# A change to a kernel

A Trainium2 kernel in raw Bass. Each change is traced through the code before it is run; then its result is given, and at the end why.

## The inputs

The reference program's inputs, by name, type and shape:

~~~text
r_x: float32 [1024, 2048]
ids: int32 [1024, 4]
tbl_0: float32 [1000, 4]
tbl_1: float32 [1000000, 4]
tbl_2: float32 [1000, 4]
tbl_3: float32 [1000000, 4]
W_top1: float32 [2560, 512]
b_top1: float32 [512]
W_top2: float32 [512, 256]
b_top2: float32 [256]
W_top3: float32 [256, 1]
L0_rec_er_W1: float32 [2048, 2048]
L0_rec_er_b1: float32 [2048]
L0_rec_er_g1: float32 [2048]
L0_rec_er_be1: float32 [2048]
L0_rec_er_W2: float32 [2048, 2048]
L0_rec_er_b2: float32 [2048]
L0_rec_ei_W1: float32 [2048, 2048]
L0_rec_ei_b1: float32 [2048]
L0_rec_ei_g1: float32 [2048]
L0_rec_ei_be1: float32 [2048]
L0_rec_ei_W2: float32 [2048, 2048]
L0_rec_ei_b2: float32 [2048]
L0_rec_Wq_r: float32 [512, 512]
L0_rec_bq_r: float32 [512]
L0_rec_Wq_i: float32 [512, 512]
L0_rec_bq_i: float32 [512]
L0_rec_Wk_r: float32 [512, 512]
L0_rec_bk_r: float32 [512]
L0_rec_Wk_i: float32 [512, 512]
L0_rec_bk_i: float32 [512]
L0_rec_Wv_r: float32 [512, 512]
L0_rec_bv_r: float32 [512]
L0_rec_Wv_i: float32 [512, 512]
L0_rec_bv_i: float32 [512]
L0_rec_Wo_r: float32 [512, 512]
L0_rec_bo_r: float32 [512]
L0_rec_Wo_i: float32 [512, 512]
L0_rec_bo_i: float32 [512]
L0_rec_int_Wr: float32 [4, 512, 512]
L0_rec_int_Wi: float32 [4, 512, 512]
L0_rec_meas_Mr: float32 [512, 512]
L0_rec_meas_Mi: float32 [512, 512]
L0_rec_post_W: float32 [512, 512]
L0_rec_post_b: float32 [512]
L0_rec_post_g: float32 [512]
L0_rec_post_be: float32 [512]
~~~

## The kernel

This version passes the check below. Parts that the changes do not touch are left out, as marked.

~~~python
# ... lines 1 to 4 stand in the diff
F32R = mybir.dt.float32r
BF16 = mybir.dt.bfloat16
I32 = mybir.dt.int32
U32 = mybir.dt.uint32
ACT = mybir.ActivationFunctionType
ALU = mybir.AluOpType
AX_X = mybir.AxisListType.X
P = 128
B = 1024
IN = 2048
D = 512
NT = 4
H = 8
HD = D // H
BANK = 512
KT = IN // P
DK = D // P
GROUP = 4
CB = 128
CHUNKS = B // CB
# ... lines 25 to 30 stand in the diff
    def sb(self, name, shape, dt=F32):
        return self.ctx.enter_context(self.nc.sbuf_tensor(self.prefix + name, shape, dt))
    def psum(self, name, shape):
        return self.ctx.enter_context(self.nc.psum_tensor(self.prefix + name, shape, F32))
    def sem(self, name):
        return self.ctx.enter_context(self.nc.semaphore(self.prefix + name))
QR, QI, KR, KI, VR, VI = range(6)
# ... lines 38 to 41 left out
M2, M4, M5, M3, M6, M1, M7 = range(7)
# ... lines 43 to 47 left out
ORDER = 2 * ((M6, M2, M4, M5, M3, M1, M7),) + 2 * ((M2, M4, M5, M3, M6, M1, M7),)
# ... lines 49 to 55 stand in the diff
    HALF = B // 2
    QUARTER = B // 4
    TILES = 4 * KH
    SLOTS = 4
    AHEAD = 3
    X_JOBS = 4 * KH
    MEANS_AT = M3
    W_TOP_AT = ((2, M1), (3, M4), (3, M3), (3, M1))
# ... lines 64 to 70 stand in the diff
        w_lo = m_.sb("w_lo", [P, RING, 2 * HALF], F32R)
        x_sum = m_.sb("x_sum", [P, 2, HALF])
        x_hi = m_.sb("x_hi", [P, RING, HALF], F32R)
        x_lo = m_.sb("x_lo", [P, RING, HALF], F32R)
        square = m_.sb("square", [P, 2, HALF])
        stats = m_.sb("stats", [P, 2, 2, B])
        bias = m_.sb("bias", [P, MATS * KT])
        ln_g = m_.sb("ln_g", [P, 2 * KT])
        ln_b = m_.sb("ln_b", [P, 2 * KT])
        mean_w = m_.sb("mean_w", [P, P])
        top_hi = m_.sb("top_hi", [P, 2, D], F32R)
        top_lo = m_.sb("top_lo", [P, 2, D], F32R)
        acc = m_.psum("acc", [P, 8, BANK])
        consts_in = m_.sem("consts_in")
        w_in = [m_.sem(f"w_in{i}") for i in range(PAIRS)]
# ... lines 86 to 94 left out
        bank_free = m_.sem("bank_free")
# ... lines 96 to 98 left out
        squared = m_.sem("squared")
        summed = m_.sem("summed")
        stored = [m_.sem(f"stored{i}") for i in range(3)]
# ... lines 102 to 107 left out
        pool_set = m_.sem("pool_set")
        gathered = m_.sem("gathered")
        top_in = [m_.sem(f"top_in{i}") for i in range(2)]
# ... lines 111 to 117 stand in the diff
            return m, ORDER[m][p], k
# ... lines 119 to 183 left out
        def top_tile(u):
# ... lines 185 to 190 stand in the diff
            return 8 + 8 * number(m, p) + t + 1
        def final_count(m, name, t):
            return freed(m, FINAL_OF[name], t)
        def copied(m, p, t):
# ... lines 195 to 202 stand in the diff
                    sp.wait_ge(w_ready, s - PAIRS + 1)
                sp.dma_start(pair(s, 0), io["w_enc"][m, W_OF[p][0][0] - 1, KH * (W_OF[p][0][1] - 1) + k]
                             ).then_inc(w_in[(s + 1) % PAIRS], 16)
                if len(W_OF[p]) > 1:
                    sp.dma_start(pair(s, 1), io["w_enc"][m, W_OF[p][2][0] - 1, KH * (W_OF[p][2][1] - 1) + k]
                                 ).then_inc(w_in[(s + 1) % PAIRS], 16)
            for s in range(PAIRS):
                load(s)
            sp.dma_start(bias[:, :], io["b_enc"]).then_inc(consts_in, 16)
# ... lines 212 to 221 stand in the diff
# ... lines 222 to 234 left out
            def store(m, name):
                oh, j = {C21: (2, 1), C12: (1, 2), C22: (2, 2), C11: (1, 1)}[name]
# ... lines 237 to 243 stand in the diff
# ... lines 244 to 295 left out
            pool.wait_ge(stored[1], 32 * MATS)
            pool.wait_ge(stored[2], 32 * MATS)
# ... lines 298 to 305 stand in the diff
# ... lines 306 to 320 left out
            def copy(m, p, t):
# ... lines 322 to 341 left out
                elif p == M5:
                    act.wait_ge(stored[0], 64 * m + 32)
# ... lines 344 to 357 stand in the diff
                               bias=ln_b[:, e * KT + f:e * KT + f + 1]).then_inc(gelu_done, 1)
# ... lines 359 to 369 left out
            for s in range(STEPS):
                m, p, k = at(s)
# ... lines 372 to 378 stand in the diff
# ... lines 379 to 384 left out
                if h_at(s - 1):
# ... lines 386 to 393 stand in the diff
                    dve.wait_ge(w_in[(s + 1) % PAIRS], landed(s))
# ... lines 395 to 417 left out
            def add(m, p, t):
# ... lines 419 to 425 stand in the diff
                    into(1, bank_free, freed(m, M6, t), bank_free, ALU.subtract)
# ... lines 427 to 447 left out
            def add_stats(m, name, t):
                q = TILES * m + KH * name + t
                half = cols(1 if name in (C21, C11) else 2)
# ... lines 451 to 457 stand in the diff
# ... lines 458 to 494 left out
            for s in range(STEPS):
# ... lines 496 to 503 left out
                for tile in stats_at(s):
# ... lines 505 to 511 stand in the diff
# ... lines 512 to 518 left out
                for u in tops_at(s - 1):
# ... lines 520 to 527 stand in the diff
                for k in range(KH):
# ... lines 529 to 543 left out
                    if k < KH - 1:
# ... lines 545 to 551 stand in the diff
# ... lines 552 to 554 left out
            for m in range(MATS):
                for p in ORDER[m]:
# ... lines 557 to 563 stand in the diff
    W_TILES = 6 * DK
    START = len(ATT_START)
    EARLY = 8
    with ExitStack() as ctx:
# ... lines 568 to 572 left out
# ... lines 573 to 579 stand in the diff
        peak = m.sb("peak", [P, H * BLK])
# ... lines 581 to 590 stand in the diff
# ... lines 591 to 593 left out
        bank_free = [m.sem(f"bank_free{i}") for i in range(4)]
        scores_done = m.sem("scores_done")
        squared = m.sem("squared")
# ... lines 597 to 605 left out
# ... lines 606 to 614 stand in the diff
# ... lines 615 to 633 left out
        def in_tokens(t):
# ... lines 635 to 646 stand in the diff
# ... lines 647 to 660 left out
# ... lines 661 to 668 stand in the diff
# ... lines 669 to 674 left out
            for odd in range(2):
                for blk in range(BLK):
                    sp.dma_start(stage[odd * HD:(odd + 1) * HD, 0:DK, blk * P:(blk + 1) * P],
                                 out[0, blk, 0:HD, odd::2, :]).then_inc(once_in, 16)
            sp.dma_start(stage[:, DK:2 * DK, :], io["w_o"][0]
# ... lines 680 to 696 stand in the diff
                    act.wait_ge(tile_in[i % 4], 16 * (i // 4 - 1))
                act.activation(kept((w_hi, s_hi), i), raw(i), ACT.Identity).then_inc(hi_done, 1)
# ... lines 699 to 722 left out
            def square(c, mt):
# ... lines 724 to 726 left out
                act.activation(sq[:, mt % 2, :, :, :].rearrange("p x r t -> p (x r t)"), ps[:, 4 + mt, :],
# ... lines 728 to 734 stand in the diff
# ... lines 735 to 759 left out
# ... lines 760 to 776 stand in the diff
# ... lines 777 to 875 left out
# ... lines 876 to 883 stand in the diff
# ... lines 884 to 927 left out
            def mix(c, blk):
# ... lines 929 to 931 left out
                elif blk >= 2:
                    pe.wait_ge(mixed_out, BLK * c + blk - 1)
                pe.wait_ge(bank_free[blk], 6 * c + 7)
# ... lines 935 to 941 stand in the diff
# ... lines 942 to 956 left out
                for blk in range(BLK):
                    mix(c, blk)
# ... lines 959 to 965 stand in the diff
        m = Mem(nc, ctx, "out_")
# ... lines 967 to 969 left out
        x_hi = m.sb("x_hi", [P, 2, DK, TOK], F32R)
# ... lines 971 to 979 stand in the diff
        hi_done = m.sem("hi_done")
        split_done = m.sem("split_done")
        ready = m.sem("ready")
        free = m.sem("free")
        stored = [m.sem(f"stored{i}") for i in range(2)]
# ... lines 985 to 991 stand in the diff
            return START if isinstance(c, int) and c == 0 else START + 2 * (c - 1) + r + 1
        def pieces(r):
# ... lines 994 to 1002 stand in the diff
                        sp.dma_start(to[odd * HD:(odd + 1) * HD, :, blk * P:(blk + 1) * P],
                                     src[c, blk, r * HD:(r + 1) * HD, odd::2, :]).then_inc(landed, 16)
# ... lines 1005 to 1009 left out
            def load_int(c):
                for i in range(2):
                    sp.wait_ge(int_split, 2 * c + i + 1)
# ... lines 1013 to 1024 stand in the diff
# ... lines 1025 to 1042 left out
            sp.dma_start(top[:, 1, :, :].bitcast(F32), scratch["top_w"][0].rearrange("s p d -> p s d")
                         ).then_inc(next_in, 16)
# ... lines 1045 to 1055 stand in the diff
            def evacuate(c, r):
                act.wait_ge(stored[r], 16 * (c + 1))
                for mt in range(DK):
                    act.wait_ge(ready, 8 * c + 4 * r + mt + 1)
                    act.activation(out_st[:, r, :, mt, :].rearrange("p n (g b) -> p n g b", b=QB),
                                   ps[:, 4 * r + mt, :].rearrange("p (g n b) -> p n g b", n=NT, b=QB),
                                   ACT.Identity, bias=bias[:, r, mt:mt + 1]).then_inc(free, 1)
            for r in range(2):
                if r:
                    act.wait_ge(second_in, 16 * 9)
                for raw, hi, lo, kt in pieces(r):
                    act.activation(hi[:, r, kt, :], raw[:, kt, :], ACT.Identity).then_inc(hi_done, 1)
            with act.Fori(0, CHUNKS - 1) as c:
                for r in range(2):
                    evacuate(c, r)
# ... lines 1071 to 1078 stand in the diff
                                  ALU.subtract).then_inc(split_done, 1)
            def split_int(c, i):
                tile = (slice(None), bass.ds(2 * c + i, 1), slice(None), slice(None))
                staged = int_stage[:, i:i + 1, :, :]
                dve.wait_ge(int_in[i], 16 * c + 16)
                dve.tensor_scalar(int_w["hi"][tile], staged, 1.0, None, ALU.mult).then_inc(int_hi, 1)
                dve.wait_ge(int_hi, 2 * c + i + 1)
                dve.tensor_tensor(int_w["lo"][tile], staged, int_w["hi"][tile].bitcast(F32),
                                  ALU.subtract).then_inc(int_split, 1)
            dve.sem_inc(int_split, 2)
            for r in range(2):
                for i, (raw, hi, lo, kt) in enumerate(pieces(r)):
# ... lines 1091 to 1096 stand in the diff
                for r in range(2):
                    split_x(c, r)
                    split_int(c, r)
# ... lines 1100 to 1107 stand in the diff
                    if not start:
                        pe.wait_ge(split_done, place(c, r))
                    for mt in range(DK):
                        pe.wait_ge(free, 8 * c + 4 * r + mt + 1)
                        for kt in range(DK):
                            if start and mt == 0:
                                pe.wait_ge(split_done, 2 * DK * r + 2 * kt + 2)
                            hi = w_hi[:, r, kt, mt * P:(mt + 1) * P]
                            lo = w_lo[:, r, kt, mt * P:(mt + 1) * P]
                            pe.matmul(ps[:, 4 * r + mt, :], hi, x_hi[:, r, kt, :], start=kt == 0, stop=False)
                            pe.matmul(ps[:, 4 * r + mt, :], hi, x_lo[:, r, kt, :], start=False, stop=False)
                            last = pe.matmul(ps[:, 4 * r + mt, :], lo, x_hi[:, r, kt, :], start=False,
                                             stop=kt == DK - 1)
                        last.then_inc(ready, 1)
# ... lines 1122 to 1128 stand in the diff
    W_LOADS = 4
    TILES = NT * CHUNKS
    TINY = 1e-36
    ZERO_SQ = 1.0201e-36
    with ExitStack() as ctx:
# ... lines 1134 to 1146 left out
        ps = m.psum("ps", [P, 8, BANK])
# ... lines 1148 to 1151 left out
        HALF, HC = B // 2, CHUNKS // 2
# ... lines 1153 to 1157 left out
        amp = m.sb("amp", [P, DK, HALF])
# ... lines 1159 to 1161 left out
        w_split = m.sem("w_split")
        a_split = m.sem("a_split")
        neg_done = m.sem("neg_done")
        ready = m.sem("ready")
        free = m.sem("free")
# ... lines 1167 to 1183 left out
        sup_scaled = m.sem("sup_scaled")
        stored = m.sem("stored")
        half_in = m.sem("half_in")
# ... lines 1187 to 1192 left out
        amp_sq = m.sem("amp_sq")
        amp_stored = m.sem("amp_stored")
        top_in = m.sem("top_in")
# ... lines 1196 to 1202 stand in the diff
            return [(a, b, all(b not in q for q in PAIRS[:p])) for a, b in (PAIRS[p], PAIRS[p][::-1])]
# ... lines 1204 to 1216 left out
# ... lines 1217 to 1224 stand in the diff
# ... lines 1225 to 1233 left out
                sp.dma_start(stage[:, t % 2, :, :], io["w_head"][t]).then_inc(tile_in[t % 2], 16)
# ... lines 1235 to 1284 left out
            sp.dma_start(stage[:, 1, :, :], dst[HC + 1]).then_inc(half_in, 16)
# ... lines 1286 to 1299 stand in the diff
            pool.wait_ge(quarter_set, 2)
            nc.gpsimd.tensor_tensor(strength[:, :].rearrange("p (c x) -> p c x", c=CHUNKS),
                                    strength[:, :].rearrange("p (c x) -> p c x", c=CHUNKS),
                                    quarter[:, :].unsqueeze(1).broadcast_to([P, CHUNKS, NT * NT]),
                                    ALU.mult).then_inc(quarter_set, 1)
            def load_top(c, n):
                pool.wait_ge(top_used, NT * c + n)
                half, row = c // 4, (c % 4) * NT + n
                pool.dma_start(top[:, 0, :, :].bitcast(F32),
                             scratch["top_x"][row, :, :, half * HALF:(half + 1) * HALF].rearrange("s p b -> p s b")
                             ).then_inc(top_in, 16)
                pool.dma_start(top[:, 1, :, :].bitcast(F32), scratch["top_w"][row].rearrange("s p d -> p s d")
                             ).then_inc(top_in, 16)
            for c in range(CHUNKS):
# ... lines 1314 to 1321 stand in the diff
                act.wait_ge(tile_in[n % 2], 16 * (2 * c + n // 2 + 1 + (0 if early else W_LOADS // 2)))
# ... lines 1323 to 1386 left out
            def chunk(c):
# ... lines 1388 to 1423 left out
                if not last(c):
# ... lines 1425 to 1429 left out
# ... lines 1430 to 1438 stand in the diff
# ... lines 1439 to 1457 left out
# ... lines 1458 to 1465 stand in the diff
# ... lines 1466 to 1618 left out
# ... lines 1619 to 1626 stand in the diff
                    return int_w["hi"][:, t, kt % 2, :], int_w["lo"][:, t, kt % 2, :]
# ... lines 1628 to 1640 left out
            def chunk(c):
                for n in range(NT):
# ... lines 1643 to 1649 left out
                    for comp, outs in ((RE, ((R, 0), (I, 1))), (IM, ((I, 0),)), (NEG, ((R, 1),))):
                        if comp == NEG:
                            pe.wait_ge(neg_done, NT * c + n + 1)
                        for kt in range(DK):
# ... lines 1654 to 1658 left out
                            for out, part in outs:
                                wh, wl = weights(n, part, kt)
                                pe.matmul(out, hi, wh, start=comp == RE and kt == 0, stop=False)
# ... lines 1662 to 1667 stand in the diff
# ... lines 1668 to 1683 left out
            for mt in range(DK):
# ... lines 1685 to 1687 left out
                for bank, wt, comp, begin in ((real, 0, RE, True), (imag, 0, IM, True), (imag, M_TILES, RE, False),
# ... lines 1689 to 1694 left out
                    for kt in range(DK):
# ... lines 1696 to 1700 left out
# ... lines 1701 to 1707 stand in the diff
    MEAS_R, MEAS_I, POST, TOP1, TOP2, W_TILES = 0, 4, 8, 12, 16, 18
    W_LOADS = W_TILES // 2
# ... lines 1710 to 1720 stand in the diff
        c_hi = m.sb("c_hi", [P, DK, HALF], F32R)
# ... lines 1722 to 1724 left out
        sums = m.sb("sums", [P, 2, HALF])
# ... lines 1726 to 1733 stand in the diff
        w_hi_done = m.sem("w_hi_done")
        w_split = m.sem("w_split")
        top_x_in = m.sem("top_x_in")
        mean_set = m.sem("mean_set")
        amp_in = m.sem("amp_in")
# ... lines 1739 to 1744 left out
        amp_sq = m.sem("amp_sq")
# ... lines 1746 to 1762 left out
# ... lines 1763 to 1769 stand in the diff
# ... lines 1770 to 1773 left out
        def lo_of(hb, what):
# ... lines 1775 to 1792 stand in the diff
            load_top_x(1, top_x_in)
            for hb in range(2):
# ... lines 1795 to 1810 stand in the diff
                act.activation(w_hi[:, w:w + 2, :], w_stage[:, i % 2, :, :], ACT.Identity).then_inc(w_hi_done, 1)
# ... lines 1812 to 1896 left out
# ... lines 1897 to 1904 stand in the diff
                dve.tensor_tensor(w_lo[:, w:w + 2, :], w_stage[:, i % 2, :, :],
# ... lines 1906 to 1980 left out
# ... lines 1981 to 1988 stand in the diff
# ... lines 1989 to 2043 left out
            def top_3(hb):
                pe.wait_ge(top2_out, 2 * hb + 2)
                for mt in range(2):
# ... lines 2047 to 2053 stand in the diff
            measure(0, range(4))
# ... lines 2055 to 2061 left out
            top_3(0)
# ... lines 2063 to 2068 stand in the diff
        "top_x": nc.dram_tensor("top_x", (KT, 2, P, B), F32).ap(),
        "top_w": nc.dram_tensor("top_w", (KT, 2, P, D), F32).ap(),
        "top": nc.dram_tensor("top", (DK, P, B), F32).ap(),
        "mixed": nc.dram_tensor("mixed", (CHUNKS, NT, P, H, P), F32).ap(),
        "attn": nc.dram_tensor("attn", (CHUNKS, 2, NT, P, DK * CB), F32).ap(),
        "amp": nc.dram_tensor("amp", (DK, P, B // 2), F32).ap(),
        "sup": nc.dram_tensor("sup", (CHUNKS, P, 2, D), F32).ap(),
    }
    with ExitStack() as ctx:
        m = Mem(nc, ctx, "keep_")
        keep = {
# ... lines 2080 to 2097 stand in the diff
    from concourse.bass_utils import run_bass_kernel_spmd as run
# ... lines 2099 to 2107 left out
    int_w = np.stack([v["int_Wr"], v["int_Wi"]], axis=1).transpose(0, 1, 3, 2)
# ... lines 2109 to 2133 left out
    io = {name: nc.dram_tensor(name, a.shape, mybir.dt.from_np(a.dtype), kind="ExternalInput").ap()
          for name, a in arrays.items()}
# ... lines 2136 to 2140 left out
~~~

## The check

Each version is built for the chip and then run in the instruction-level simulator with its race detector on. The run must end, and the outputs must be finite and agree with the reference within bounds. A version can fail by a data race, a semaphore race, a deadlock, NaN or inf, wrong values, a read of memory that it has not written, or a refusal by the build. The simulator fills memory that was never written with NaN and refuses most reads of bytes that still belong to an earlier tile.

## Change 1, to the kernel above

~~~diff
--- before.py
+++ after.py
@@ -1,4 +1,6 @@
 from contextlib import ExitStack
+from dataclasses import dataclass
+from typing import Callable
 import concourse.bass as bass
 from concourse import mybir
 F32 = mybir.dt.float32
@@ -25,6 +27,14 @@
 TOK = CB * NT
 LN_EPS = 1e-5
 EPS = 1e-8
+@dataclass
+class Stage:
+    on_sync: Callable
+    on_gpsimd: Callable
+    on_scalar: Callable
+    on_vector: Callable
+    on_tensor: Callable
+    sems: dict
 class Mem:
     def __init__(self, nc, ctx, prefix):
         self.nc, self.ctx, self.prefix = nc, ctx, prefix
@@ -49,7 +59,7 @@
 C21, C22, C12, C11 = range(4)
 FINAL = {M4: C21, M3: C12, M1: C22, M7: C11}
 FINAL_OF = {C21: M4, C12: M3, C22: M1, C11: M7}
-def encoders(nc, io, scratch, keep):
+def encoders(nc, io, scratch, keep, late):
     MATS, PRODS, KH = 4, 7, KT // 2
     STEPS = MATS * PRODS * KH
     RING, PAIRS = 4, 3
@@ -64,7 +74,8 @@
     with ExitStack() as ctx:
         m_ = Mem(nc, ctx, "enc_")
         raw = m_.sb("raw", [P, 4, KH, HALF])
-        c_buf = m_.sb("c_buf", [P, 3, KH, HALF])
+        c_buf = m_.sb("c_buf", [P, 2, KH, HALF])
+        c_late = late[:, :, :]
         w_carried = keep["carry"][:, :, :].rearrange("p (s a h) b -> p s a (h b)", s=2, a=2)
         w_more = m_.sb("w_more", [P, 2, HALF * 2])
         w_hi = m_.sb("w_hi", [P, RING, 2 * HALF], F32R)
@@ -111,7 +122,6 @@
         top_hi_done = m_.sem("top_hi_done")
         top_split = m_.sem("top_split")
         top_stored = [m_.sem(f"top_stored{i}") for i in range(2)]
-        block = ctx.enter_context(nc.Block())
         pre = scratch["pre"]
         def at(s):
             m, p, k = s // (PRODS * KH), s // KH % PRODS, s % KH
@@ -185,6 +195,8 @@
             return ((1, 1), (1, 2), (2, 1), (2, 2))[u // KH], u % KH
         def top_raw(u):
             return x_tile(*top_tile(u)) if u < X_JOBS else top_lo[:, u % 2, :].bitcast(F32)
+        def c_tiles(buf, tiles):
+            return c_late[:, tiles, :] if buf == 2 else c_buf[:, buf, tiles, :]
         def c_of(name):
             return {C21: 0, C12: 0, C22: 1, C11: 2}[name]
         def freed(m, p, t):
@@ -195,8 +207,7 @@
             return 24 * m + 8 * (M2, M4, M5).index(p) + t + 1
         def stat_count(m, name):
             return 64 * m + 16 * (name + 1)
-        @block.sync
-        def _(sp):
+        def on_sync(sp):
             def load(s):
                 m, p, k = at(s)
                 if s >= PAIRS:
@@ -212,10 +223,12 @@
             sp.dma_start(ln_g[:, :], io["ln_g"]).then_inc(consts_in, 16)
             sp.dma_start(ln_b[:, :], io["ln_b"]).then_inc(consts_in, 16)
             sp.dma_start(keep["top_bias"][:, :], io["b_top"]).then_inc(consts_in, 16)
+            sp.dma_start(keep["qk_bias"][:, :, :], io["b_qk"]).then_inc(consts_in, 16)
+            sp.dma_start(keep["v_bias"][:, :], io["b_v"]).then_inc(consts_in, 16)
+            sp.dma_start(keep["o_bias"][:, :, :], io["b_o"]).then_inc(consts_in, 16)
             for s in range(PAIRS, STEPS):
                 load(s)
-        @block.gpsimd
-        def _(pool):
+        def on_gpsimd(pool):
             def load_x(n):
                 (i, j), k = x_at(n)
                 if n >= SLOTS:
@@ -237,7 +250,7 @@
                 for part in range(2):
                     pool.wait_ge(bank_free, final_count(m, name, 4 * part + 3))
                     pool.dma_start(pre[4 * m + 2 * (oh - 1) + part, :, :, cols(j)].rearrange("m p b -> p m b"),
-                                   c_buf[:, c_of(name), 4 * part:4 * part + 4, :]).then_inc(stored[c_of(name)], 16)
+                                   c_tiles(c_of(name), slice(4 * part, 4 * part + 4))).then_inc(stored[c_of(name)], 16)
             def load_top(u):
                 pool.wait_ge(top_stored[u % 2], 32 * (u // 2))
                 pool.dma_start(top_lo[:, u % 2, :].bitcast(F32), io["w_top"][u - X_JOBS]).then_inc(top_in[u % 2], 16)
@@ -298,8 +311,7 @@
             pool.wait_ge(gathered, 16 * (1 + NT * CHUNKS + 8))
             for i in range(2):
                 pool.wait_ge(top_stored[i], 32 * (X_JOBS + KT) // 2)
-        @block.scalar
-        def _(act):
+        def on_scalar(act):
             def split_w(s):
                 p = at(s)[1]
                 if s >= RING:
@@ -344,14 +356,14 @@
                     if m < 2:
                         act.wait_ge(summed, stat_count(m, C21))
                 at_bias = KT * m + t + (KH if p == M2 else 0)
-                act.activation(c_buf[:, 2 if p == M4 else 0, t, :], acc[:, t, :], ACT.Identity,
+                act.activation(c_tiles(2 if p == M4 else 0, t), acc[:, t, :], ACT.Identity,
                                bias=bias[:, at_bias:at_bias + 1]).then_inc(act_free, 1)
             def square_tile(m, name, t):
                 q = TILES * m + KH * name + t
                 act.wait_ge(bank_free, final_count(m, name, t))
                 if q >= 2:
                     act.wait_ge(summed, 2 * (q - 2) + 2)
-                act.activation(square[:, q % 2, :], c_buf[:, c_of(name), t, :], ACT.Square).then_inc(squared, 1)
+                act.activation(square[:, q % 2, :], c_tiles(c_of(name), t), ACT.Square).then_inc(squared, 1)
             def gelu(e, n, ij, k, f):
                 act.wait_ge(norm_done, TILES * e + n + 1)
                 act.activation(x_tile(ij, k), x_tile(ij, k), ACT.Gelu, scale=ln_g[:, e * KT + f:e * KT + f + 1],
@@ -372,7 +384,7 @@
                 split_w(s)
                 split_x(s)
                 if s == KH + 1:
-                    act.wait_ge(consts_in, 64)
+                    act.wait_ge(consts_in, 112)
                 if k == 1 and s >= KH:
                     over, ended, _ = at(s - KH)
                     if ended in (M2, M4, M5) or (ended == M6 and over < 2):
@@ -386,8 +398,7 @@
                     gelu(*h_at(s - 1))
                 for u in tops_at(s):
                     split_top(u)
-        @block.vector
-        def _(dve):
+        def on_vector(dve):
             def sum_w(s):
                 op = W_OF[at(s)[1]]
                 if len(op) > 1:
@@ -419,7 +430,7 @@
                 dve.wait_ge(bank_ready, 8 * number(m, p) + t + 1)
                 def into(buf, since, landed_in, count, op=ALU.add):
                     dve.wait_ge(since, landed_in)
-                    dve.tensor_tensor(c_buf[:, buf, t, :], c_buf[:, buf, t, :], acc[:, t, :], op).then_inc(count, 1)
+                    dve.tensor_tensor(c_tiles(buf, t), c_tiles(buf, t), acc[:, t, :], op).then_inc(count, 1)
                 if p in (M2, M4, M5):
                     dve.wait_ge(act_free, copied(m, p, t))
                 if p == M2 and m < 2:
@@ -451,7 +462,7 @@
                 dve.wait_ge(bank_free, final_count(m, name, t))
                 if q % TILES >= 1:
                     dve.wait_ge(summed, 2 * q - 1)
-                dve.tensor_tensor(stats[:, m, 0, half], stats[:, m, 0, half], c_buf[:, c_of(name), t, :],
+                dve.tensor_tensor(stats[:, m, 0, half], stats[:, m, 0, half], c_tiles(c_of(name), t),
                                   ALU.add).then_inc(summed, 1)
                 dve.wait_ge(squared, q + 1)
                 if q % TILES >= 1:
@@ -505,7 +516,7 @@
                     add_stats(*tile)
                 if k == 1 and s >= KH:
                     if s == KH + 1:
-                        dve.wait_ge(consts_in, 64)
+                        dve.wait_ge(consts_in, 112)
                     over, ended, _ = at(s - KH)
                     if ended != M6 or over >= 2:
                         for t in range(KH):
@@ -520,8 +531,7 @@
                     split_top(u)
             for t in range(KH):
                 add(MATS - 1, M7, t)
-        @block.tensor
-        def _(pe):
+        def on_tensor(pe):
             def product(m, p):
                 done = number(m, p)
                 means = m in (1, 2) and p == MEANS_AT
@@ -545,7 +555,7 @@
                         last.then_inc(step_used, 1)
             def means(e):
                 done = number(1 + e, MEANS_AT)
-                pe.wait_ge(pool_set, 1)
+                pe.wait_ge(pool_set, 3)
                 pe.wait_ge(summed, 64 * (e + 1))
                 pe.wait_ge(bank_free, 8 * done + 4)
                 for i in range(2):
@@ -557,7 +567,14 @@
                     if m in (1, 2) and p == MEANS_AT:
                         means(m - 1)
                     product(m, p)
-def attention(nc, io, scratch, keep):
+        return Stage(on_sync, on_gpsimd, on_scalar, on_vector, on_tensor, {
+            "finished": (bank_free, 8 + 8 * MATS * PRODS),
+            "carried": (gathered, 16 * (1 + NT * CHUNKS + 8)),
+            "ident": (pool_set, 3),
+            "low_half_stored": ((stored[0], 64 * MATS), (stored[1], 32 * MATS)),
+            "high_half_stored": (stored[2], 32 * MATS),
+            "top_stored": tuple((sem, 32 * (X_JOBS + KT) // 2) for sem in top_stored)})
+def attention(nc, io, scratch, keep, late, encoded):
     BLK = TOK // P
     QUAD = 32
     QB = QUAD // NT
@@ -573,7 +590,8 @@
         s_lo = m.sb("s_lo", [P, 2, DK, TOK], F32R)
         q = m.sb("q", [P, 2, 2, TOK])
         kk = m.sb("kk", [P, 2, 2, 2, TOK])
-        val = m.sb("val", [P, BLK, H, 2, HD])
+        val_early = late[:, 4:8, :].rearrange("p t b -> p (t b)").rearrange("p (k h r d) -> p k h r d", k=2, h=H, r=2)
+        val_own = m.sb("val", [P, 2, H, 2, HD])
         sq = m.sb("sq", [P, 2, 2 * BLK, 2, QUAD])
         mask = m.sb("mask", [P, QB])
         prob = m.sb("prob", [P, H, BLK, NT])
@@ -581,10 +599,10 @@
         total = m.sb("total", [P, H * BLK])
         wide = sq[:, :, :, :, :].rearrange("p s x r t -> p (s x r) t")
         wide_t = m.sb("wide_t", [P, H, BLK, P])
-        out_st = m.sb("out_st", [P, 2, H, P])
-        qk_bias = m.sb("qk_bias", [P, 4, DK])
+        out_st = late[:, 0:4, :].rearrange("p t b -> p (t b)").rearrange("p (s h n) -> p s h n", s=2, h=H)
+        qk_bias = keep["qk_bias"]
         neg_bias = m.sb("neg_bias", [P, DK])
-        v_bias = m.sb("v_bias", [P, H])
+        v_bias = keep["v_bias"]
         ps = m.psum("ps", [P, 8, BANK])
         once_in = m.sem("once_in")
         tile_in = [m.sem(f"tile_in{i}") for i in range(4)]
@@ -606,9 +624,10 @@
         mixed_out = m.sem("mixed_out")
         stored = [m.sem(f"stored{i}") for i in range(2)]
         set_up = m.sem("set_up")
-        block = ctx.enter_context(nc.Block())
         s_src = scratch["pre"]
         out = scratch["mixed"]
+        def val(blk):
+            return val_own[:, blk, :, :, :] if blk < 2 else val_early[:, blk - 2, :, :, :]
         def place(*tile):
             return ATT_START.index(tile)
         def order(c, mt, j):
@@ -635,12 +654,9 @@
             return t.rearrange("p (n g b) -> p g n b", n=NT, b=QB)
         def tokens(t):
             return t.rearrange("p (g n b) -> p g n b", n=NT, b=QB)
-        @block.sync
-        def _(sp):
+        def on_sync(sp):
             sp.sem_inc(stored[0], 16)
             sp.sem_inc(stored[1], 16)
-            sp.dma_start(qk_bias[:, :, :], io["b_qk"]).then_inc(once_in, 16)
-            sp.dma_start(v_bias[:, :], io["b_v"]).then_inc(once_in, 16)
             def load_start(i):
                 kind, a, b = ATT_START[i]
                 sp.wait_ge(split_done, i - 3 if i >= EARLY + 4 else i - EARLY + 1)
@@ -661,8 +677,11 @@
             def store(c, blk):
                 sp.wait_ge(mixed_out, BLK * c + blk + 1)
                 sp.dma_start(out[c, blk], out_st[:, blk % 2, :, :]).then_inc(stored[blk % 2], 16)
+            for sem, count in encoded.sems["low_half_stored"]:
+                sp.wait_ge(sem, count)
             for i in range(EARLY, START):
                 load_start(i)
+            sp.wait_ge(*encoded.sems["high_half_stored"])
             with sp.Fori(0, CHUNKS - 1) as c:
                 load(c + 1, range(0, 6))
                 store(c, 0)
@@ -680,17 +699,16 @@
                          ).then_inc(once_in, 16)
             for blk in range(BLK):
                 store(CHUNKS - 1, blk)
-            for i in range(2):
-                sp.wait_ge(stored[i], 16 * (1 + CHUNKS * BLK // 2))
-            sp.wait_ge(once_in, 32 + 16 * (2 * BLK + 1))
-        @block.gpsimd
-        def _(pool):
+        def on_gpsimd(pool):
+            pool.wait_ge(*encoded.sems["finished"])
             nc.gpsimd.memset(wide_t[:, :, :, :], 0.0).then_inc(set_up, 1)
-        @block.scalar
-        def _(act):
+        def on_scalar(act):
             act.sem_inc(bank_free[QI], 1)
             act.sem_inc(bank_free[KI], 1)
-            act.wait_ge(once_in, 32)
+            act.wait_ge(*encoded.sems["finished"])
+            act.wait_ge(*encoded.sems["carried"])
+            for sem, count in encoded.sems["low_half_stored"] + encoded.sems["top_stored"]:
+                act.wait_ge(sem, count)
             act.activation(neg_bias[:, :], qk_bias[:, KI, :], ACT.Identity, scale=-1.0).then_inc(set_up, 1)
             def split_start(i):
                 if i >= EARLY:
@@ -728,7 +746,7 @@
                                ACT.Square).then_inc(squared, 1)
             def evacuate_v(c, v):
                 act.wait_ge(gemm_ready, 24 * c + 16 + v + 1)
-                act.activation(val[:, v % BLK, :, v // BLK, :], ps[:, v % 4, :].rearrange("p (h d) -> p h d", h=H),
+                act.activation(val(v % BLK)[:, :, v // BLK, :], ps[:, v % 4, :].rearrange("p (h d) -> p h d", h=H),
                                ACT.Copy).then_inc(bank_free[v % 4], 1)
             def split_range(mt):
                 for i in {1: range(16, 20), 2: range(20, 24), 3: range(24, START)}[mt]:
@@ -760,17 +778,20 @@
             for i in range(2 * EARLY):
                 split_start(i)
             act.wait_ge(set_up, 3)
+            act.wait_ge(*encoded.sems["high_half_stored"])
             chunk(0, False)
             with act.Fori(1, CHUNKS - 1) as c:
                 chunk(c, False)
             chunk(CHUNKS - 1, True)
-        @block.vector
-        def _(dve):
+        def on_vector(dve):
             dve.sem_inc(bank_free[QR], 1)
             dve.sem_inc(bank_free[KR], 1)
+            dve.wait_ge(*encoded.sems["finished"])
+            dve.wait_ge(*encoded.sems["ident"])
+            for sem, count in encoded.sems["low_half_stored"] + encoded.sems["top_stored"]:
+                dve.wait_ge(sem, count)
             dve.tensor_reduce(mask[:, :], keep["ident"][:, :].rearrange("p (g b) -> p b g", b=QB), AX_X,
                               ALU.add).then_inc(set_up, 1)
-            dve.wait_ge(once_in, 32)
             def split_start(i):
                 dve.wait_ge(hi_done, i + 1)
                 dve.tensor_tensor(kept((w_lo, s_lo), i), raw(i), kept((w_hi, s_hi), i).bitcast(F32),
@@ -876,8 +897,7 @@
             with dve.Fori(1, CHUNKS - 1) as c:
                 chunk(c, False)
             chunk(CHUNKS - 1, True)
-        @block.tensor
-        def _(pe):
+        def on_tensor(pe):
             def project(c, mt, parts=(QR, QI, KR, KI)):
                 for j in parts:
                     pe.wait_ge(bank_free[j], 6 * c + mt + 1)
@@ -935,7 +955,7 @@
                 pair = 4 + 2 * (blk % 2)
                 for h in range(H):
                     last = pe.matmul(ps[:, pair + h // 4, (h % 4) * P:(h % 4 + 1) * P],
-                                     val[:, blk, h, :, :].rearrange("p r d -> p (r d)"), wide_t[:, h, blk, :],
+                                     val(blk)[:, h, :, :].rearrange("p r d -> p (r d)"), wide_t[:, h, blk, :],
                                      start=True, stop=True)
                 last.then_inc(mixed, 1)
             def chunk(c):
@@ -959,7 +979,11 @@
             chunk(0)
             with pe.Fori(1, CHUNKS) as c:
                 chunk(c)
-def out_proj(nc, io, scratch, keep, int_w, top):
+        return Stage(on_sync, on_gpsimd, on_scalar, on_vector, on_tensor, {
+            "finished": (mixed_out, BLK * CHUNKS),
+            "carried": (once_in, 16 * (2 * BLK + 1)),
+            "stored": tuple((sem, 16 * (1 + CHUNKS * BLK // 2)) for sem in stored)})
+def out_proj(nc, io, scratch, keep, int_w, top, attended):
     AHEAD = 6
     QB = 32 // NT
     with ExitStack() as ctx:
@@ -971,9 +995,8 @@
         x_lo = m.sb("x_lo", [P, 2, DK, TOK], F32R)
         out_st = m.sb("out_st", [P, 2, NT, DK, CB])
         int_stage = m.sb("int_stage", [P, 2, 2, D])
-        bias = m.sb("bias", [P, 2, DK])
+        bias = keep["o_bias"]
         ps = m.psum("ps", [P, 8, BANK])
-        bias_in = m.sem("bias_in")
         tile_in = [m.sem(f"tile_in{i}") for i in range(2)]
         second_in = m.sem("second_in")
         next_in = m.sem("next_in")
@@ -985,7 +1008,6 @@
         int_in = [m.sem(f"int_in{i}") for i in range(2)]
         int_hi = m.sem("int_hi")
         int_split = m.sem("int_split")
-        block = ctx.enter_context(nc.Block())
         src, dst = scratch["mixed"], scratch["attn"]
         START = 4 * DK
         def place(c, r):
@@ -994,9 +1016,7 @@
             w_raw = stage[:, 1, :, :] if r == 0 else out_st[:, 1, :, :, :].rearrange("p n k b -> p n (k b)")
             x_raw = stage[:, 0, :, :] if r == 0 else int_stage[:, :, :, :].rearrange("p i k d -> p (i k) d")
             return [piece for kt in range(DK) for piece in ((w_raw, w_hi, w_lo, kt), (x_raw, x_hi, x_lo, kt))]
-        @block.sync
-        def _(sp):
-            sp.dma_start(bias[:, :, :], io["b_o"]).then_inc(bias_in, 16)
+        def on_sync(sp):
             def load_x(c, r, to, landed):
                 for odd in range(2):
                     for blk in range(NT):
@@ -1013,12 +1033,15 @@
                     sp.dma_start(int_stage[:, i, :, :], io["w_int"][2 * c + i]).then_inc(int_in[i], 16)
             sp.sem_inc(stored[0], 16)
             sp.sem_inc(stored[1], 16)
+            sp.wait_ge(*attended.sems["finished"])
             sp.dma_start(out_st[:, 1, :, :, :].rearrange("p n k b -> p n (k b)"), io["w_o"][1]).then_inc(second_in, 16)
             load_x(0, 1, pieces(1)[1][0], second_in)
             sp.wait_ge(split_done, 2 * DK)
             for r in range(2):
                 load_x(1, r, stage[:, r, :, :], tile_in[r])
             sp.wait_ge(split_done, START)
+            for sem, count in attended.sems["stored"]:
+                sp.wait_ge(sem, count)
             load_int(0)
             store(0)
             with sp.Fori(1, AHEAD) as c:
@@ -1045,11 +1068,12 @@
             store(CHUNKS - 1)
             for r in range(2):
                 sp.wait_ge(stored[r], 16 * (CHUNKS + 1))
-            sp.wait_ge(next_in, 64)
-        @block.scalar
-        def _(act):
+        def on_gpsimd(pool):
+            pass
+        def on_scalar(act):
             act.sem_inc(free, 8)
-            act.wait_ge(bias_in, 16)
+            act.wait_ge(*attended.sems["finished"])
+            act.wait_ge(*attended.sems["carried"])
             def split_x(c, r):
                 act.wait_ge(tile_in[r], 128 * c)
                 act.activation(x_hi[:, r, :, :], stage[:, r, :, :], ACT.Identity).then_inc(hi_done, 1)
@@ -1071,8 +1095,7 @@
                     split_x(c + 1, r)
             for r in range(2):
                 evacuate(CHUNKS - 1, r)
-        @block.vector
-        def _(dve):
+        def on_vector(dve):
             def split_x(c, r):
                 dve.wait_ge(hi_done, place(c, r))
                 dve.tensor_tensor(x_lo[:, r, :, :], stage[:, r, :, :], x_hi[:, r, :, :].bitcast(F32),
@@ -1091,6 +1114,8 @@
                     dve.wait_ge(hi_done, 2 * DK * r + i + 1)
                     dve.tensor_tensor(lo[:, r, kt, :], raw[:, kt, :], hi[:, r, kt, :].bitcast(F32),
                                       ALU.subtract).then_inc(split_done, 1)
+            for sem, count in attended.sems["stored"]:
+                dve.wait_ge(sem, count)
             for r in range(2):
                 split_int(0, r)
             with dve.Fori(1, AHEAD) as c:
@@ -1100,8 +1125,7 @@
             for c in range(AHEAD, CHUNKS):
                 for r in range(2):
                     split_x(c, r)
-        @block.tensor
-        def _(pe):
+        def on_tensor(pe):
             def chunk(c):
                 for r in range(2):
                     start = isinstance(c, int) and c == 0
@@ -1122,7 +1146,12 @@
             chunk(0)
             with pe.Fori(1, CHUNKS) as c:
                 chunk(c)
-def interference(nc, io, scratch, keep, int_w, top):
+        return Stage(on_sync, on_gpsimd, on_scalar, on_vector, on_tensor, {
+            "finished": (free, 8 + 8 * CHUNKS),
+            "carried": (next_in, 64),
+            "weights": (int_split, 2 + 2 * AHEAD),
+            "stored": tuple((sem, 16 * (CHUNKS + 1)) for sem in stored)})
+def interference(nc, io, scratch, keep, int_w, top, projected, ahead):
     RE, IM, NEG = range(3)
     PAIRS = [(0, 1), (0, 2), (1, 2), (0, 3), (1, 3), (2, 3)]
     N_PAIRS = len(PAIRS)
@@ -1196,7 +1225,6 @@
         top_used = m.sem("top_used")
         top_out = m.sem("top_out")
         top_stored = m.sem("top_stored")
-        block = ctx.enter_context(nc.Block())
         src, dst = scratch["attn"], scratch["sup"]
         strength = keep["strength"]
         def terms(p):
@@ -1217,8 +1245,7 @@
         def staged(c, n):
             early = isinstance(c, int) and NT * c + n < 2
             return NT * c + n + 1 + (0 if early else W_LOADS)
-        @block.sync
-        def _(sp):
+        def on_sync(sp):
             sp.sem_inc(stored, 16)
             def load(c, n):
                 sp.dma_start(stage[:, n % 2, :, :], src[c, :, n].rearrange("r p x -> p r x")
@@ -1286,14 +1313,19 @@
             sp.wait_ge(stored, 16 * CHUNKS)
             sp.wait_ge(spent, NT * (CHUNKS + 1))
             sp.dma_start(w[:, 0:2, :], dst[HC + 2]).then_inc(half_in, 16)
+            sp.wait_ge(top_used, TILES)
+            sp.wait_ge(ready, TILES)
+            ahead(sp)
             for mt in range(DK):
                 sp.wait_ge(amp_sq, mt + 1)
                 sp.dma_start(scratch["amp"][mt], amp[:, mt, :]).then_inc(amp_stored, 16)
             sp.wait_ge(amp_stored, 16 * DK)
             sp.wait_ge(top_stored, 64)
             sp.wait_ge(half_in, 16 * (HC + 3))
-        @block.gpsimd
-        def _(pool):
+        def on_gpsimd(pool):
+            pool.wait_ge(*projected.sems["finished"])
+            for sem, count in projected.sems["stored"]:
+                pool.wait_ge(sem, count)
             nc.gpsimd.memset(quarter[:, :], 0.25).then_inc(quarter_set, 1)
             pool.wait_ge(quarter_set, 1)
             nc.gpsimd.memset(quarter[:, ::NT + 1], 1.0).then_inc(quarter_set, 1)
@@ -1314,8 +1346,7 @@
                 for n in range(NT):
                     if c or n:
                         load_top(c, n)
-        @block.scalar
-        def _(act):
+        def on_scalar(act):
             act.sem_inc(free, 2)
             def split_hi(c, n):
                 early = isinstance(c, int) and NT * c + n < 2
@@ -1430,9 +1461,12 @@
                     inverse(c + 1, 1)
                     negate_a(c + 1, 2)
                     split_hi(c + 1, 3)
+            act.wait_ge(*projected.sems["carried"])
             split_hi(0, 0)
             negate_a(0, 0)
             split_hi(0, 1)
+            for sem, count in projected.sems["stored"]:
+                act.wait_ge(sem, count)
             for t in range(W_LOADS):
                 act.wait_ge(tile_in[t % 2], 16 * (t // 2 + 2))
                 act.activation(w3_hi[:, t, :, :], stage[:, t % 2, :, :], ACT.Identity).then_inc(hi_done, 1)
@@ -1458,8 +1492,7 @@
             scale_sup(CHUNKS - 1)
             square_meas(2)
             square_meas(3)
-        @block.vector
-        def _(dve):
+        def on_vector(dve):
             dve.sem_inc(spent, NT)
             def add_squares(c, n):
                 dve.wait_ge(squares, NT * c + n + 1)
@@ -1619,8 +1652,7 @@
             for mt in range(DK):
                 dve.wait_ge(meas_sq, 2 * mt + 2)
                 dve.tensor_tensor(amp[:, mt, :], amp[:, mt, :], im_sq[:, mt % 2, :], ALU.add).then_inc(amp_sq, 1)
-        @block.tensor
-        def _(pe):
+        def on_tensor(pe):
             def weights(n, part, kt):
                 if n < 3:
                     t = n * 4 + part * 2 + kt // 2
@@ -1662,6 +1694,8 @@
                                 pe.matmul(out, hi, wl, start=False, stop=False)
                                 step = pe.matmul(out, lo, wh, start=False, stop=comp != RE and kt == DK - 1)
                     step.then_inc(ready, 1)
+            for end in ("finished", "carried", "weights"):
+                pe.wait_ge(*projected.sems[end])
             chunk(0)
             with pe.Fori(1, 3) as c:
                 chunk(c)
@@ -1701,7 +1735,11 @@
                         step = pe.matmul(ps[:, bank, :], lo, x_hi, start=False, stop=not begin and kt == DK - 1)
                     if not begin:
                         step.then_inc(measured, 1)
-def head(nc, io, scratch, keep):
+        return Stage(on_sync, on_gpsimd, on_scalar, on_vector, on_tensor, {
+            "finished": (amp_sq, DK),
+            "products": (ready, TILES),
+            "states": ((half_in, 16 * (HC + 3)), (sup_scaled, CHUNKS))})
+def head(nc, io, scratch, keep, before):
     HALF = B // 2
     HC = HALF // CB
     RE, IM, NEG = range(3)
@@ -1710,11 +1748,13 @@
     W_ORDER = [4, 5, 0, 1, 2, 3, 6, 7, 8]
     with ExitStack() as ctx:
         m = Mem(nc, ctx, "head_")
-        w_stage = m.sb("w_stage", [P, 2, 2, D])
         w_hi = m.sb("w_hi", [P, W_TILES, D], F32R)
         w_lo = m.sb("w_lo", [P, W_TILES, D], F32R)
+        x_hi = m.sb("x_hi", [P, 3, DK, HALF], F32R)
+        w_stage = m.sb("w_stage", [P, 2, 2, D])
+        bias = m.sb("bias", [P, 5, DK])
+        mean_w = m.sb("mean_w", [P, P])
         sup = keep["carry"][:, :, :].rearrange("p (c r) d -> p c r d", c=HC)
-        x_hi = m.sb("x_hi", [P, 3, DK, HALF], F32R)
         x_lo = m.sb("x_lo", [P, 3, DK, HALF], F32R)
         amp = m.sb("amp", [P, DK, HALF])
         im_sq = m.sb("im_sq", [P, 2, HALF])
@@ -1726,8 +1766,6 @@
         stat = m.sb("stat", [P, 3, HALF])
         h2 = m.sb("h2", [P, 2, HALF])
         y = m.sb("y", [1, 2, HALF])
-        bias = m.sb("bias", [P, 5, DK])
-        mean_w = m.sb("mean_w", [P, P])
         ps = m.psum("ps", [P, 8, BANK])
         bias_in = m.sem("bias_in")
         w_in = [m.sem(f"w_in{i}") for i in range(2)]
@@ -1763,7 +1801,6 @@
         top3 = m.sem("top3")
         top3_out = m.sem("top3_out")
         stored = m.sem("stored")
-        block = ctx.enter_context(nc.Block())
         top_part, out = scratch["top"], io["out"]
         AMP, Z, H1 = range(3)
         TURN = {(0, AMP): 0, (0, Z): 4, (1, AMP): 8, (1, Z): 12, (0, H1): 16, (1, H1): 20}
@@ -1775,18 +1812,20 @@
             return x_lo[:, (RE, IM, NEG)[what], :, :] if hb else c_lo[:, :, :]
         def top_x(hb):
             return act_b if hb else amp
-        @block.sync
-        def _(sp):
+        def load_w(sp, i):
+            sp.dma_start(w_stage[:, i % 2, :, :], io["w_head"][W_ORDER[i]]).then_inc(w_in[i % 2], 16)
+        def ahead(sp):
+            for i in range(2):
+                load_w(sp, i)
+            sp.dma_start(bias[:, :, :], io["b_head"]).then_inc(bias_in, 16)
+        def on_sync(sp):
             def load_top_x(hb, landed):
                 sp.dma_start(top_x(hb)[:, :, :],
                              top_part[:, :, hb * HALF:(hb + 1) * HALF].rearrange("k p b -> p k b")).then_inc(landed, 16)
-            for i, t in enumerate(W_ORDER):
-                if i >= 2:
-                    sp.wait_ge(w_split, i - 1)
-                sp.dma_start(w_stage[:, i % 2, :, :], io["w_head"][t]).then_inc(w_in[i % 2], 16)
-                if i == 1:
-                    sp.dma_start(amp[:, :, :], scratch["amp"].rearrange("k p b -> p k b")).then_inc(amp_in, 16)
-                    sp.dma_start(bias[:, :, :], io["b_head"]).then_inc(bias_in, 16)
+            sp.dma_start(amp[:, :, :], scratch["amp"].rearrange("k p b -> p k b")).then_inc(amp_in, 16)
+            for i in range(2, W_LOADS):
+                sp.wait_ge(w_split, i - 1)
+                load_w(sp, i)
             sp.wait_ge(c_split, TURN[1, AMP] + DK)
             load_top_x(0, amp_in)
             sp.wait_ge(summed, 12)
@@ -1795,16 +1834,15 @@
                 sp.wait_ge(top3_out, hb + 1)
                 sp.dma_start(out[hb], y[0:1, hb, :]).then_inc(stored, 16)
             sp.wait_ge(stored, 32)
-        @block.gpsimd
-        def _(pool):
+        def on_gpsimd(pool):
+            pool.wait_ge(*before["interference"].sems["products"])
             nc.gpsimd.memset(mean_w[:, :], 1.0 / D).then_inc(mean_set, 1)
             for hb in range(2):
                 for mt in range(DK):
                     pool.wait_ge(var, 4 * hb + 1)
                     nc.gpsimd.tensor_tensor(act_a[:, mt, :], act_a[:, mt, :], stat[:, 0, :],
                                             ALU.subtract).then_inc(centred, 1)
-        @block.scalar
-        def _(act):
+        def on_scalar(act):
             def split_w(i):
                 act.wait_ge(w_in[i % 2], 16 * (i // 2 + 1))
                 w = 2 * W_ORDER[i]
@@ -1897,8 +1935,7 @@
             h1(1)
             h2_out(1)
             result(1)
-        @block.vector
-        def _(dve):
+        def on_vector(dve):
             def split_w(i):
                 dve.wait_ge(w_hi_done, i + 1)
                 w = 2 * W_ORDER[i]
@@ -1981,8 +2018,7 @@
             normalise(1)
             top1_out(0)
             top1_out(1)
-        @block.tensor
-        def _(pe):
+        def on_tensor(pe):
             def product(bank, w, cols, hi_x, lo_x, first, end):
                 hi, lo = w_hi[:, w, cols], w_lo[:, w, cols]
                 pe.matmul(ps[:, bank, :], hi, hi_x, start=first, stop=False)
@@ -2047,7 +2083,10 @@
                     last = pe.matmul(ps[0:1, B_TOP3[hb], :], bias[:, 4, mt:mt + 1], h2[:, mt, :],
                                      start=mt == 0, stop=mt == 1)
                 last.then_inc(top3, 1)
+            for sem, count in before["interference"].sems["states"]:
+                pe.wait_ge(sem, count)
             turn(RE)
+            pe.wait_ge(*before["interference"].sems["finished"])
             post(0)
             pe.wait_ge(x_split, 1)
             turn(IM)
@@ -2063,6 +2102,7 @@
             top_1(1)
             top_2(1)
             top_3(1)
+        return Stage(on_sync, on_gpsimd, on_scalar, on_vector, on_tensor, {}), ahead
 def build(nc, io):
     scratch = {
         "pre": nc.dram_tensor("pre", (16, GROUP, P, B), F32).ap(),
@@ -2080,18 +2120,61 @@
             "ident": m.sb("ident", [P, P]),
             "carry": m.sb("carry", [P, 8, BANK]),
             "top_bias": m.sb("top_bias", [P, DK]),
+            "qk_bias": m.sb("qk_bias", [P, 4, DK]),
+            "v_bias": m.sb("v_bias", [P, H]),
+            "o_bias": m.sb("o_bias", [P, 2, DK]),
             "ids": m.sb("ids", [P, CHUNKS, NT], I32),
             "strength": m.sb("strength", [P, CHUNKS * NT * NT]),
         }
-        encoders(nc, io, scratch, keep)
-        attention(nc, io, scratch, keep)
+        with ExitStack() as early:
+            late = Mem(nc, early, "late_").sb("tiles", [P, 8, BANK])
+            encoded = encoders(nc, io, scratch, keep, late)
+            attended = attention(nc, io, scratch, keep, late, encoded)
+        before = {}
+        headed, ahead = head(nc, io, scratch, keep, before)
         with ExitStack() as later:
             w = Mem(nc, later, "int_")
             int_w = {part: w.sb("w_" + part, [P, 12, 2, D], F32R) for part in ("hi", "lo")}
             top = w.sb("top", [P, 2, 2, BANK], F32R)
-            out_proj(nc, io, scratch, keep, int_w, top)
-            interference(nc, io, scratch, keep, int_w, top)
-        head(nc, io, scratch, keep)
+            projected = out_proj(nc, io, scratch, keep, int_w, top, attended)
+            interfered = interference(nc, io, scratch, keep, int_w, top, projected, ahead)
+        before["interference"] = interfered
+        with nc.Block() as block:
+            @block.sync
+            def _(sp):
+                encoded.on_sync(sp)
+                attended.on_sync(sp)
+                projected.on_sync(sp)
+                interfered.on_sync(sp)
+                headed.on_sync(sp)
+            @block.gpsimd
+            def _(pool):
+                encoded.on_gpsimd(pool)
+                attended.on_gpsimd(pool)
+                projected.on_gpsimd(pool)
+                interfered.on_gpsimd(pool)
+                headed.on_gpsimd(pool)
+            @block.scalar
+            def _(act):
+                encoded.on_scalar(act)
+                attended.on_scalar(act)
+                projected.on_scalar(act)
+                interfered.on_scalar(act)
+                headed.on_scalar(act)
+            @block.vector
+            def _(dve):
+                encoded.on_vector(dve)
+                attended.on_vector(dve)
+                projected.on_vector(dve)
+                interfered.on_vector(dve)
+                headed.on_vector(dve)
+            @block.tensor
+            def _(pe):
+                encoded.on_tensor(pe)
+                attended.on_tensor(pe)
+                projected.on_tensor(pe)
+                interfered.on_tensor(pe)
+                headed.on_tensor(pe)
 def kernel(**inputs):
     import numpy as np
     import concourse.bacc as bacc
~~~

### Trace

1. Hunks in order.
   - `Stage` holds five engine functions and `sems`. `encoders` takes `late`. `c_buf` shrinks from 3 buffers to 2, and `c_tiles` sends buffer 2 to `late`.
   - `encoders` loads qk, v and o biases into `keep`. `consts_in` waits go 64 to 112, and `means` waits `pool_set` 3.
   - `attention`: `val` blocks 2 and 3 and `out_st` move to `late`; bias loads go; waits on `encoded` come.
   - `out_proj`: bias is from `keep`; waits on `attended`; the final `next_in` wait goes.
   - `interference`: waits on `projected`; `ahead(sp)` before the amplitude stores.
   - `head`: buffers reordered, first two weight loads and bias moved into `ahead`, waits on `before`.
   - `build`: five blocks become one; `head` is laid out before `int_w`.

2. Do the new views fit? `late` is 8 x 512 = 4096 values per partition. `late[:, 0:4, :]` has 2048 = 2 x 8 x 128 for `out_st`. `late[:, 4:8, :]` has 2048 = 2 x 8 x 2 x 64 for `val_early`. `val(blk)[:, :, r, :]` is [P, 8, 64], matching the PSUM view. `c_tiles(2, slice(4, 8))` is [P, 4, 512]. Encoder storage trades 16 KiB for 16 KiB and `keep` grows by 64 + 32 + 32 bytes, so the growth is small.

3. Constants: bias, `ln_g`, `ln_b`, `top_bias` and three more make 7 x 16 = 112. ScalarE and VectorE wait for all 112, so the later reads of `keep` biases come after the landing. The remaining `once_in` DMAs are 2 x 4 + 1 = 9, or 144, which is `16 * (2 * BLK + 1)`.

4. Encoders to attention. `bank_free` ends at `8 + 8 * 27 + 7 + 1` = 232, equal to `8 + 8 * MATS * PRODS` = 8 + 224. `stored[0]` gets C21 and C12, four DMAs per matrix: 64 x 4 = 256. `stored[1]` and `stored[2]` get 32 x 4 = 128. `top_stored` ends at 32 x 48 / 2 = 768 each. All end counts match.

5. Can attention overwrite encoder data? ScalarE and VectorE wait for finished, the low stores and the top stores before their first write. The last VectorE add follows all PE products through `bank_ready`. The Pool queue waits for `stored[1]`, `stored[2]`, `gathered` and `top_stored` at its encoder end, then finished, before `wide_t` is cleared. SyncE's first start load, i = 8, waits `split_done` 1, which follows those waits.

6. Is `late` safe without `stored[2]` at that point? ScalarE waits `high_half_stored` before `chunk(0, False)`, hence before any `evacuate_v` into tiles 4..7. `out_st` is written after a `mix`, which needs values that `evacuate_v` writes after that wait. For DRAM, start loads precede the `stored[2]` wait. C12 and C22 use `cols(2)`, C21 and C11 use `cols(1)`; the low-half name fits if `cols(2)` is the first half. The definition of `cols` is left out, so this stays a small risk.

7. PSUM at the same seam: `sem_inc` on `bank_free[QR]` now happens before encoder completion would be known to PE. The printed incs themselves touch no bank. PE's first projection depends on split operands, whose splits follow finished; the exact wait is left out. `ident` is held by `pool_set` 3 on VectorE, and `set_up` 3 passes it on.

8. Attention to out projection. `mixed_out` ends at 4 x 8 = 32. ScalarE waits it and `once_in` 144 before `hi_done`; VectorE follows `hi_done`; PE follows `split_done`, so the 8 early `free` counts do no harm. SyncE loads chunk 1 of `mixed` before the `stored` waits. The last mixed block needed its `out_st` slot back, so the stores of chunks 0 and 1 should be complete; the slot wait is left out. `int_w` begins where `late` did, and `split_int(0, r)` stands behind both `stored` waits at 16 x 17 = 272, so the final DMA reads of `out_st` are closed.

9. Out projection to interference. `free` ends at 8 + 64 = 72, `int_split` at 2 + 12 = 14, `stored` at 144, `next_in` at 64. PE waits the first two and `next_in`. ScalarE splits two inputs before waiting for `stored`. Its own last evacuation waited for `ready` 64, so PE reads of projection operands are over. Only `out_st` is still being read by DMA: it follows four 16 KiB tensors and others in layout, and the tail tensors are guarded by the later `stored` wait. The interference layout is partly left out. Pool waits for finished and stored.

10. Head overlay. `w_hi` and `w_lo` take 36 KiB each and `x_hi` 24 KiB: 96 KiB, exactly the two 48 KiB parts of `int_w`. `w_stage`, 8 KiB, lies on `top`, 8 KiB. `ahead` runs after `top_used` 32 and `ready` 32, so it overwrites no live `top`. `bias` (80 bytes) and `mean_w` (512 bytes) fall on the first stage buffer, behind `ready` 32; which buffer that is, is left out. ScalarE writes `w_hi` only after its own `square_meas(3)`, which follows PE's last measurement.

11. Head reads. SyncE loads `amp` after `amp_sq` 4 and `amp_stored` 64. PE waits `half_in` and `sup_scaled` before `turn(RE)` and `amp_sq` before `post(0)`. Turn's bank map is left out. Loads 0 and 1 come from `ahead`, 2..8 wait `w_split` 1..7: nine loads, with the same counts as before. `before` is filled before `headed` functions run. No cycle: `ahead` needs only products.

12. Semaphores: the `with ExitStack() as ctx` of each stage function closes at its `return Stage(...)`, before any instruction is emitted. Would a closed semaphore be handed out again? If so, `w_in` of the head would share with a projection count. `Mem.sem` is unchanged, and the separate blocks show no clear; the printed lines do not show the release rule. The Trainium skill gives 256 semaphores per NeuronCore (overview page), of which some are reserved, so separate numbers for all stages are conceivable. No fault is proved here.

13. Weighing. All handover counts match their producers, and no cycle or size fault appeared. The riskiest new access is the write of `int_w` over `late` while mixed stores drain, closed by `for sem, count in attended.sems["stored"]` ahead of `split_int`. The remaining doubt is the 592 bytes of step 10, turn's banks and semaphore reuse, of which an unordered access is the likeliest failure. The forecast is a pass.

Verdict before the run: it passes the check (chance of passing: 70 in 100).

### Result

The version passed the check. It also gave the right result on a Trainium2 chip.

## Why change 1 passed

A near version failed with a data race:

~~~text
RaceCondition: Single-core race (core 0)
READ(keep_ident) without proper synchronization with prior op WRITE(keep_ident) which is Pool instruction #12, but this READ is only synchronized with Pool instructions through #10.
Prior Instruction I-1220 :  PL TensorScalarAffineSelect out=[dt.float32@keep_ident_set:[[128, 128], [1, 128]]] in=[R[Pool_val_1065353216_1221], dt.float32@keep_ident_set:[[128, 128], [1, 128]]] base=0 pattern=[[-1, 128]] channel_multiplier=1 compare_op=AluOpType.not_equal fill_value=nan  update:S[enc_pool_set]++1
[cut]
~~~

From that version to this one:

~~~diff
--- before.py
+++ after.py
@@ -556,5 +556,5 @@
             def means(e):
                 done = number(1 + e, MEANS_AT)
-                pe.wait_ge(pool_set, 1)
+                pe.wait_ge(pool_set, 3)
                 pe.wait_ge(summed, 64 * (e + 1))
                 pe.wait_ge(bank_free, 8 * done + 4)
@@ -571,4 +571,5 @@
             "finished": (bank_free, 8 + 8 * MATS * PRODS),
             "carried": (gathered, 16 * (1 + NT * CHUNKS + 8)),
+            "ident": (pool_set, 3),
             "low_half_stored": ((stored[0], 64 * MATS), (stored[1], 32 * MATS)),
             "high_half_stored": (stored[2], 32 * MATS),
@@ -787,4 +788,5 @@
             dve.sem_inc(bank_free[KR], 1)
             dve.wait_ge(*encoded.sems["finished"])
+            dve.wait_ge(*encoded.sems["ident"])
             for sem, count in encoded.sems["low_half_stored"] + encoded.sems["top_stored"]:
                 dve.wait_ge(sem, count)
~~~

The fused block could most easily have broken at a value handed over by the queue that made it. `keep["ident"]` is written on Pool and counted on `pool_set`. In the near version, the only printed wait on that count was `pe.wait_ge(pool_set, 1)` in `means`, and VectorE had `finished`, the store counts and the top counts. As far as the printed lines show, no wait behind `finished` reaches the last count of `pool_set`, so it likely does not cover Pool's last write of `keep["ident"]`. The message fits this: the write is Pool instruction #12, the READ is synchronized only through #10, and I-1220 (`TensorScalarAffineSelect`) itself does `update:S[enc_pool_set]++1`.

The reader is not named. Likely it is `dve.tensor_reduce(mask[:, :], keep["ident"]...`, the printed attention read. This version exports `"ident": (pool_set, 3)`, puts `dve.wait_ge(*encoded.sems["ident"])` before that read, and raises the wait in `means` to 3. `mask` then increments `set_up`, and ScalarE's `set_up` 3 inherits the order.

The deciding rule fits the message: with no drain or barrier between, an access is ordered after another engine's work only as far as the waits reach, directly or through another engine. In the passing kernel with separate blocks, the boundary between the encoder block and the attention block likely protected the read. Whether either of the two waits alone would suffice is not run.

The trace in hindsight. The forecast was right. Step 7 touched the deciding place: "`ident` is held by `pool_set` 3 on VectorE, and `set_up` 3 passes it on". The three `set_up` increments are the memset, `neg_bias` and `mask`. It did not trace the Pool writes or the raised wait in `means`, and step 13 ranked `int_w` over `late` above it. Recounts give 112, 144, 232, 256, 768, 272, 72, 14 and 96 KiB as stated. 

Steps 6, 7, 8, 9, 10 and 11 rested partly on left-out lines (`cols`, projection waits, slot waits, layouts, turn's banks), and step 12 on an unseen release rule. The pass settles these for the simulator's check. The chip run shows a right result, not the absence of every race.

To carry over. When separate blocks are fused into one, list every kept buffer that a later stage reads. Check that the reader's wait, direct or through another engine, reaches the count of the last write, not merely the producer's first.
